# A change to a kernel

A Trainium2 kernel in raw Bass. Each change is traced through the code before it is run; then its result is given, and at the end why.

## The inputs

From the reference program:

~~~python
kernel_name = 'mk_decoder_preln_d1_seqx_r8_5c9738'
~~~

The reference program's inputs, by name, type and shape:

~~~text
x: float32 [4, 512, 128]
ctx_1024: float32 [4, 77, 128]
L0_attn_Wu: float32 [256, 128]
L0_attn_bu: float32 [256]
L0_attn_Wv: float32 [256, 128]
L0_attn_bv: float32 [256]
L0_attn_Wo: float32 [128, 256]
L0_attn_bo: float32 [128]
L0_attn_zero: float32 [8, 1]
L0_attn_pos: float32 [8, 255]
L0_xattn_Wq: float32 [128, 16, 64]
L0_xattn_Wk: float32 [128, 16, 64]
L0_xattn_Wv: float32 [128, 16, 64]
L0_xattn_Wo: float32 [16, 64, 128]
L0_xattn_proj: float32 [128, 64]
L0_ffn_router_w: float32 [8, 128]
L0_ffn_w_gate: float32 [8, 256, 128]
L0_ffn_w_up: float32 [8, 256, 128]
L0_ffn_w_down: float32 [8, 128, 256]
~~~

## The kernel

This version passes the check below. Parts that the changes do not touch are left out, as marked.

~~~python
import concourse.bass as bass
from concourse import mybir
from contextlib import ExitStack
F32 = mybir.dt.float32
F32R = mybir.dt.float32r
BF16 = mybir.dt.bfloat16
I32 = mybir.dt.int32
U32 = mybir.dt.uint32
ALU = mybir.AluOpType
ACT = mybir.ActivationFunctionType
AX = mybir.AxisListType
P = 128
NB = 4
POS = 512
TPB = POS // P
TILES = NB * TPB
D1 = 256
MH, MHD = 8, 32
CTX = 77
H, DH, M = 16, 64, 128
HA = P + 2
G = 4
NG = H // G
UNITS = H // 2
LAG = 3
E, HID = 8, 256
TOKENS = NB * POS
TOPK = 2
CAP = TOKENS
ROW = P + 2
PAD_ROW = E * CAP
BLOCKS = 40
RING = 8
EARLY = 2 * RING
LATE = BLOCKS - EARLY
EBITS = 3
LN_EPS = 1e-5
RMS_EPS = 1e-8
RELU_EPS = 1e-3
RATIO = float(M) ** -0.5
NO_DEST = TOPK * TOKENS
def decoder_kernel(nc, x, ctxT, wuv, bu, bv, woaT, bo, coef, wkv, wqo, projT, router, wgu, wd,
                   out, xs, ys):
    with ExitStack() as ctx:
        def sb(name, shape, dt=F32, stack=ctx):
            return stack.enter_context(nc.sbuf_tensor(name, shape, dt))
        def sem(name):
            return ctx.enter_context(nc.semaphore(name))
        X = sb("X", [P, TILES, P])
# ... lines 50 to 68 left out
        before = sb("before", [P, P], BF16)
# ... lines 70 to 78 left out
            def sa(name, shape, dt=F32):
                return sb(name, shape, dt, first)
# ... lines 81 to 105 left out
            xnT_lo = sa("xnT_lo", [P, POS], F32R)
            v_hist = sa("v_hist", [P, NB, 2, POS])
            u_sb = sa("u_sb", [P, 2, POS])
            ln1 = sa("ln1", [P, 9, TILES])
            p_half = sa("p_half", [P, TILES])
            p_mone = sa("p_mone", [P, TILES])
        V_EPS, RSTD, STD, RMS, INV, SCALE, ONE_RSTD, NEG_SHIFT, SHIFT = range(9)
        wgu_hi = sb("wgu_hi", [P, E, 2 * HID], F32R)
        wgu_lo = sb("wgu_lo", [P, E, 2 * HID], F32R)
        wd_hi = sb("wd_hi", [P, E, HID], F32R)
        wd_lo = sb("wd_lo", [P, E, HID], F32R)
        rows = sb("rows", [P, TOPK, TPB, ROW])
        y3T = sb("y3T", [P, POS])
        l_sub = sb("l_sub", [P, TPB, E])
        l_exp = sb("l_exp", [P, TPB, E])
        l_sum = sb("l_sum", [P, TPB])
        prob = sb("prob", [P, TPB, E])
        top_v = sb("top_v", [P, TPB, 8])
        top_i = sb("top_i", [P, TPB, 8], U32)
        top_f = sb("top_f", [P, TPB, TOPK])
# ... lines 126 to 144 left out
        with ExitStack() as second:
            def sc(name, shape, dt=F32):
                return sb(name, shape, dt, second)
            relu_z = sc("relu_z", [P, 2, POS])
            q = sc("q", [P, 2, POS])
            q_hi = sc("q_hi", [P, 4, POS], F32R)
            q_lo = sc("q_lo", [P, 4, POS], F32R)
            rden = sc("rden", [P, 2, TPB])
            wgu_raw = sc("wgu_raw", [P, 2, 2 * HID])
            wd_raw = sc("wd_raw", [P, 2, HID])
        xb = sb("xb", [P, RING, ROW])
        meta = sb("meta", [P, RING, 2], I32)
        xT_hi = sb("xT_hi", [P, 2, P], F32R)
        xT_lo = sb("xT_lo", [P, 2, P], F32R)
        silu_g = sb("silu_g", [P, 2, HID])
        hid = sb("hid", [P, 2, HID])
        hT_hi = sb("hT_hi", [P, 2, HID], F32R)
        hT_lo = sb("hT_lo", [P, 2, HID], F32R)
        yo = sb("yo", [P, RING, P])
        y_back = sb("y_back", [P, TOPK, NB, POS])
        bank = [ctx.enter_context(nc.psum_tensor(f"bank{i}", [P, POS], F32)) for i in range(2)]
        num = ctx.enter_context(nc.psum_tensor("num", [P, TPB, POS], F32))
        bank += [num[:, i, :] for i in range(4)]
        bank += [ctx.enter_context(nc.psum_tensor(f"bank{i}", [P, POS], F32)) for i in (6, 7)]
        bank = [b if i in (2, 3, 4, 5) else b[:, :] for i, b in enumerate(bank)]
        uv_bank, kv_bank, ks_bank, o_bank, t_bank = bank[0:2], bank[2:4], bank[4:6], bank[6], bank[7]
        fold_bank = uv_bank + ks_bank
        z_bank = bank[0:2]
        ld_x = [sem(f"ld_x{n}") for n in range(NB)]
        ld_proj, ld_wqo, ld_ctx, ld_wuv = map(sem, ("ld_proj", "ld_wqo", "ld_ctx", "ld_wuv"))
        ld_wkv = [sem(f"ld_wkv{g}") for g in range(NG)]
        ld_small, ld_woa = map(sem, ("ld_small", "ld_woa"))
        ld_moe = [sem("ld_moe_even"), sem("ld_moe_odd")]
        filled = sem("filled")
        waits_passed = sem("waits_passed")
        consts = sem("consts")
        stats_done = sem("stats_done")
        moments_done = sem("moments_done")
        ln1_step = sem("ln1_step")
        ctx_hi_done, ctx_lo_done = sem("ctx_hi_done"), sem("ctx_lo_done")
        wuv_hi_done, wuv_lo_done = sem("wuv_hi_done"), sem("wuv_lo_done")
# ... lines 186 to 203 left out
            sem, ("ln3_stats", "ln3_moments", "ln3_step", "y3_done", "y3T_done", "y3_twice"))
        logits_full, exp_done, rank_full = sem("logits_full"), sem("exp_done"), sem("rank_full")
        route = sem("route")
        dest_done, sent = sem("dest_done"), sem("sent")
        moe_hi_done, moe_split = sem("moe_hi_done"), sem("moe_split")
        table_step = sem("table_step")
        ld_xb = [sem(f"ld_xb{j}") for j in range(RING)]
        meta_done, tx_full, xT_hi_done, xT_lo_done = map(sem, ("meta_done", "tx_full", "xT_hi_done", "xT_lo_done"))
        gu_full, silu_done, hid_done = sem("gu_full"), sem("silu_done"), sem("hid_done")
        th_full, hT_hi_done, hT_lo_done = sem("th_full"), sem("hT_hi_done"), sem("hT_lo_done")
        dn_full, yo_done = sem("dn_full"), sem("yo_done")
        y_sent = [sem(f"y_sent{j}") for j in range(RING)]
        ld_y = [sem(f"ld_y{n}") for n in range(NB)]
        add_step = sem("add_step")
        stored = sem("stored")
        block = ctx.enter_context(nc.Block())
        def t_job(kind, n):
            order = [("xn", 0)]
            for m in range(1, NB):
                order += [("xn", m), ("out", m - 1), ("y2", m - 1)]
            order += [("out", NB - 1), ("y2", NB - 1)]
            return order.index((kind, n))
        def split_matmul(ps, a_hi, a_lo, b_hi, b_lo, start=True, stop=True):
            nc.tensor.matmul(ps, a_hi, b_hi, start=start, stop=False)
            nc.tensor.matmul(ps, a_hi, b_lo, start=False, stop=False)
            return nc.tensor.matmul(ps, a_lo, b_hi, start=False, stop=stop)
        def batch(t, n):
            return t[:, n, :] if isinstance(n, int) else t[:, bass.ds(n, 1), :].rearrange("p a c -> p (a c)")
        def tile_of(n, t):
            return X[:, TPB * n + t, :] if isinstance(n, int) else \
                X[:, bass.ds(n * TPB + t, 1), :].rearrange("p a c -> p (a c)")
# ... lines 235 to 238 left out
        FILL_ROWS = xs_blocks.shape[1]
        CONSTS = 16 + RING
        PE_MIXER, PE_OUT, PE_Y2, ACT_Y2, DVE_Y2, POOL_LN2 = 1, 2, 6, 6, 3, 2
        SPLIT = (3, 4, 6, 7, 9, 10, 12, 13)
        DVE_SPLIT = tuple(k - 2 for k in SPLIT)
        POOL_NORM = 3
        SCATTER = (13, 13, 14, 15)
        LATE_LO = (13, 14, 15)
        EARLY_LO = H - len(LATE_LO)
        DVE_NORM = 1
        DVE_ROUTE = (3, 4, 5, 5, 6, 6, 7, 7, 9, 9)
        ACT_Y3 = 6
        ACT_EXP = 8
        PE_Y3, PE_LOGITS, PE_RANKS = 6, 7, 12
        ROUTE_STEPS = 24
        TAKEN_STEP = 16
        FILLS = 3 * 16
        ROWS_EARLY, WORDS_EARLY, ROWS_LATE, WORDS_LATE = 21, 24, 50, 53
        LN1_STEPS = 10
        gu_bank, tx_bank, th_bank, dn_bank = bank[0:2], bank[2], bank[3:5], bank[5]
        def wait_past(eng, semaphore, value):
            if not isinstance(value, int) or value > 0:
                eng.wait_ge(semaphore, value)
        def wait_lo(eng, n, h):
            if h < 0:
                n, h = n - 1, h + H
            if isinstance(n, int) and n < 0:
                return
            if h in LATE_LO:
                eng.wait_ge(q_lo_late, n * len(LATE_LO) + LATE_LO.index(h) + 1)
            else:
                eng.wait_ge(q_lo_done, n * EARLY_LO + h + 1)
        def over_batches(eng, body, end):
            body(0, None)
            with eng.Fori(1, NB - 1) as n:
                body(n, n - 1)
            body(NB - 1, NB - 2)
            end()
        def wait_alone(eng, semaphore, value):
            eng.wait_ge(semaphore, value)
            if not isinstance(value, int):
                eng.sem_inc(waits_passed, 1)
        def pipeline(eng, stages, window=None, beside=None, late=None):
            depth = max(lag for lag, _ in stages)
            def tick(i, j):
                for lag, fn in stages:
                    s = i * RING + (j - lag)
                    if not isinstance(s, int) or 0 <= s < BLOCKS:
                        fn(s, (j - lag) % RING, i + (j - lag) // RING, *((j - lag,) if window else ()))
            for i in range(EARLY // RING):
                if window:
                    window(i)
                for j in range(RING):
                    tick(i, j)
                    for step in (beside or {}).get(i * RING + j, ()):
                        step()
            if late:
                late()
            with eng.Fori(EARLY // RING, BLOCKS // RING) as i:
                if window:
                    window(i)
                for j in range(RING):
                    tick(i, j)
            if window:
                window(BLOCKS // RING)
            for j in range(depth):
                tick(BLOCKS // RING, j)
        @block.sync
        def _(sp):
# ... lines 308 to 312 left out
            sp.dma_start(wuv_sb, wuv).then_inc(ld_wuv, 16)
            for dst, src in ((bias_v[:, :], bv), (bias_u[:, :], bu), (bias_o[:, :], bo), (coef_sb[:, :, :], coef)):
                sp.dma_start(dst, src).then_inc(ld_small, 16)
            sp.dma_start(router_sb[:, :], router).then_inc(ld_small, 16)
            sp.dma_start(woa_sb[:, :, :], woaT).then_inc(ld_woa, 16)
            sp.wait_ge(consts, CONSTS)
            for a in range(0, FILL_ROWS, 43):
                sp.dma_start(xs_blocks[:, a:a + 43, :],
                             pad_row[:, :].unsqueeze(1).broadcast_to([P, 43, ROW])).then_inc(filled, 16)
            sp.wait_ge(wq_lo_done, NG)
            sp.wait_ge(o_full, NB)
            sp.wait_ge(ks_free, UNITS * NB)
            for e in range(E):
                if e >= 2:
                    sp.wait_ge(moe_split, 2 * (e - 1))
                sp.dma_start(wgu_raw[:, e % 2, :], wgu[:, e, :]).then_inc(ld_moe[e % 2], 16)
                sp.dma_start(wd_raw[:, e % 2, :], wd[:, e, :]).then_inc(ld_moe[e % 2], 16)
            sp.wait_ge(table_step, ROWS_EARLY)
            sp.wait_ge(sent, 16 * TOPK * TPB * (NB - 1))
            sp.wait_ge(num_done, NB * H * TPB)
            def load_block(s, j, reused):
                row = sp.value_load(table[0:1, bass.ds(s, 1)], min_val=0, max_val=PAD_ROW)
                if reused:
                    sp.wait_ge(tx_full, s - RING + 1)
                    sp.wait_ge(meta_done, s - RING + 1)
                sp.dma_start(xb[:, j, :], xs[bass.ds(row, P), :]).then_inc(ld_xb[j], 16)
            for j in range(RING):
                load_block(j, j, False)
# ... lines 341 to 361 left out
            def const(ins):
                ins.then_inc(consts, 1)
                made.append(ins)
# ... lines 365 to 413 left out
            def split(dst_hi, dst_lo, src, done, count):
                g.tensor_copy(dst_hi, src).then_inc(done, 1)
                pool.wait_ge(done, count + 1)
                g.tensor_tensor(dst_lo, src, dst_hi, ALU.subtract).then_inc(done, 1)
            pool.wait_ge(ld_woa, 16)
            split(woa_hi[:, :, :], woa_lo[:, :, :], woa_sb[:, :, :], woa_split, 0)
            def ln_rstd(var_ap, step_sem, count):
                g.tensor_scalar(var_eps[:, :], var_ap, LN_EPS, None, ALU.add).then_inc(step_sem, 1)
                pool.wait_ge(step_sem, count + 1)
                g.tensor_tensor(rstd[:, :], var_eps[:, :], p_mhalf[:, 0:TPB], ALU.pow).then_inc(step_sem, 1)
            def ln2(n):
                pool.wait_ge(ln2_moments, TPB * (n + 1))
                ln_rstd(moments_b[:, :, 1], ln2_step, 2 * n)
# ... lines 427 to 448 left out
            def third_norm(m):
                wait_alone(pool, ln3_moments, m * TPB + TPB)
                g.tensor_scalar(var_eps[:, :], moments_b[:, :, 1], LN_EPS, None, ALU.add).then_inc(ln3_step, 1)
                if not isinstance(m, int) or m > 0:
                    wait_alone(pool, sent, m * 16 * TOPK * TPB)
                pool.wait_ge(ln3_step, m * 2 + 1)
                g.tensor_tensor(rstd[:, :], var_eps[:, :], p_mhalf[:, 0:TPB], ALU.pow).then_inc(ln3_step, 1)
                g.tensor_copy(rows[:, :, :, P].bitcast(I32),
                              batch4(dest, m).rearrange("p a k t -> p (a k) t")).then_inc(dest_done, 1)
            def batch4(t, m):
                return t[:, m:m + 1, :, :] if isinstance(m, int) else t[:, bass.ds(m, 1), :, :]
            def scatter(m, t):
                if t == 0:
                    pool.wait_ge(dest_done, m + 1)
                    pool.sem_inc(waits_passed, 1)
                    wait_alone(pool, y3_twice, m + 1)
                    wait_alone(pool, route, m * ROUTE_STEPS + ROUTE_STEPS + 1)
                for k in range(TOPK):
                    g.indirect_dma_start(
                        out=xs, out_offset=bass.IndirectOffsetOnAxis(ap=slot_i[:, t, k:k + 1], axis=0),
                        in_=rows[:, k, t, :], in_offset=None).then_inc(sent, 16)
# ... lines 470 to 483 left out
            def last_routing():
                third_norm(NB - 1)
            over_batches(pool, attention, last_routing)
            def take_meta(s, j, turn):
                wait_alone(pool, ld_xb[j], turn * 16 + 16)
                if not isinstance(s, int) or s >= RING:
                    wait_alone(pool, y_sent[j], turn * 16)
                g.tensor_copy(meta[:, j, :], xb[:, j, P:P + 2].bitcast(I32)).then_inc(meta_done, 1)
            def send(s, j, turn):
                wait_alone(pool, yo_done, s + 1)
                g.indirect_dma_start(
                    out=ys, out_offset=bass.IndirectOffsetOnAxis(ap=meta[:, j, 0:1], axis=0),
                    in_=yo[:, j, :], in_offset=None, bounds_check=NO_DEST - 1, oob_is_err=False).then_inc(y_sent[j], 16)
# ... lines 497 to 499 left out
        def _(act):
# ... lines 501 to 504 left out
            def copy(dst, src, **kw):
                return a.activation(dst, src, ACT.Copy, **kw)
# ... lines 507 to 518 left out
            def y2T_high(n):
                act.wait_ge(t_full, t_job("y2", n) + 1)
                copy(y2T_hi[:, n, :], t_bank).then_inc(y2T_hi_done, 1)
            def mixer_output(n):
                act.wait_ge(o_full, n + 1)
                if n:
                    act.wait_ge(t_full, t_job("out", n - 1) + 1)
                a.activation(outT[:, :], o_bank, ACT.Identity, bias=bias_o[:, 0:1]).then_inc(outT_done, 1)
            def wq_high(g):
                act.wait_ge(wq_full, g + 1)
                copy(feat_hi[:, POS * g:POS * (g + 1)], uv_bank[g % 2], scale=RATIO).then_inc(wq_hi_done, 1)
            for n in range(NB):
                def values(i):
                    f = NG * n + i
                    act.wait_ge(vw_full, f + 1)
                    if f >= 2:
                        act.wait_ge(ks_full, 2 * (f - 1))
                    copy(vw[:, i % 2, :, 0:P], kv_bank[1][0:CTX, :].rearrange("p (h d) -> p h d", h=G)).then_inc(vw_done, 1)
                def kvw_high(u):
                    act.wait_ge(ks_full, UNITS * n + u + 1)
                    copy(kvw_hi[:, n, 2 * HA * u:2 * HA * (u + 1)], ks_bank[u % 2][:, 0:2 * HA]).then_inc(ks_hi_done, 1)
                values(0)
                act.wait_ge(t_full, t_job("xn", n) + 1)
                if n:
                    act.wait_ge(uv_full, 4 * n)
                copy(xnT_hi[:, :], t_bank).then_inc(xnT_hi_done, 1)
                values(1)
                for i in range(4):
# ... lines 547 to 569 left out
                if n:
                    act.wait_ge(o_full, n)
                copy(o_hi[:, :, :], acc[:, n % 2, :, :]).then_inc(o_hi_done, 1)
            wq_high(2)
            wq_high(3)
# ... lines 575 to 577 left out
            def q_high(f, slot):
                act.wait_ge(q_done, f + 1)
                wait_past(act, num_done, (f - 3) * TPB)
                copy(q_hi[:, slot % 4, :], q[:, slot % 2, :]).then_inc(q_hi_done, 1)
            def turned_rows(m):
                act.wait_ge(tb_full, m + 1)
                copy(y3T[:, :], t_bank).then_inc(y3T_done, 1)
            def second_rows(m):
                act.wait_ge(y3_done, m * TPB + TPB)
                copy(rows[:, 1, :, 0:P], rows[:, 0, :, 0:P]).then_inc(y3_twice, 1)
            def exponentials(m):
                act.wait_ge(route, m * ROUTE_STEPS + 3)
                a.activation(l_exp[:, :, :], l_sub[:, :, :], ACT.Exp).then_inc(exp_done, 1)
            def attention(n, m):
                for k in range(H):
                    f = n * H + k
                    act.wait_ge(z_full, f + 1)
                    wait_past(act, q_done, f - 1)
                    a.activation(relu_z[:, k % 2, :], z_bank[k % 2], ACT.Relu).then_inc(relu_done, 1)
                    if k or m is not None:
                        q_high(f - 1, (k - 1) % H)
                    wait_lo(act, n, k - 2)
                    act.wait_ge(relu_done, f + 1)
                    copy(q[:, k % 2, :], relu_z[:, k % 2, :], bias=RELU_EPS).then_inc(q_done, 1)
                    if m is None and k in SPLIT:
                        e = SPLIT.index(k)
                        act.wait_ge(ld_moe[e % 2], 32 * (e // 2 + 1))
                        copy(wgu_hi[:, e, :], wgu_raw[:, e % 2, :]).then_inc(moe_hi_done, 1)
                        copy(wd_hi[:, e, :], wd_raw[:, e % 2, :]).then_inc(moe_hi_done, 1)
                    if m is None and k == PE_MIXER:
                        mixer_output(NB - 1)
                    if m is None and k == ACT_Y2:
                        y2T_high(NB - 1)
                    if m is not None and k == ACT_Y3:
                        turned_rows(m)
                        second_rows(m)
                    if m is not None and k == ACT_EXP:
                        exponentials(m)
            def last_routing():
                q_high(NB * H - 1, H - 1)
            over_batches(act, attention, last_routing)
            a.preload_act_table(ACT.Silu)
            def x_high(s, j, turn):
                act.wait_ge(tx_full, s + 1)
                copy(xT_hi[:, j % 2, :], tx_bank[:, 0:P]).then_inc(xT_hi_done, 1)
            def gate(s, j, turn):
                act.wait_ge(gu_full, s + 1)
                a.activation(silu_g[:, j % 2, :], gu_bank[j % 2][:, 0:HID], ACT.Silu).then_inc(silu_done, 1)
            def h_high(s, j, turn):
                act.wait_ge(th_full, s + 1)
                copy(hT_hi[:, j % 2, :], th_bank[j % 2][:, 0:HID]).then_inc(hT_hi_done, 1)
            def weigh(s, j, turn):
                act.wait_ge(dn_full, s + 1)
                act.wait_ge(meta_done, s + 1)
                a.activation(yo[:, j, :], dn_bank[:, 0:P], ACT.Copy,
                             scale=meta[:, j, 1:2].bitcast(F32)).then_inc(yo_done, 1)
            pipeline(act, [(0, x_high), (1, gate), (2, h_high), (3, weigh)], beside={
                1: [lambda: turned_rows(NB - 1), lambda: second_rows(NB - 1)],
                2: [lambda: a.preload_act_table(ACT.Exp), lambda: exponentials(NB - 1),
                    lambda: a.preload_act_table(ACT.Silu)]})
        @block.vector
        def _(dve):
            v = nc.vector
            def lo(dst, src, hi, scale=1.0, op=ALU.mult):
                return v.scalar_tensor_tensor(dst, src, scale, hi, op, ALU.subtract)
            def first_moments(n):
                dve.wait_ge(ld_x[n], 16)
                for t in range(TPB * n, TPB * (n + 1)):
                    v.bn_stats(stats[:, t, :], X[:, t, :]).then_inc(stats_done, 1)
                dve.wait_ge(stats_done, TPB * (n + 1))
                for t in range(TPB * n, TPB * (n + 1)):
                    v.bn_aggr(moments[:, t, :], stats[:, t, :]).then_inc(moments_done, 1)
            def wk_low(g):
                dve.wait_ge(wk_hi_done, g + 1)
                part = slice(POS * g, POS * (g + 1))
                lo(feat_lo[:, part], fold_bank[g], feat_hi[:, part], RATIO).then_inc(wk_lo_done, 1)
            def wvo_low(g):
                dve.wait_ge(wvo_hi_done, g + 1)
                part = slice(POS * g, POS * (g + 1))
                lo(wvo_lo[:, part], fold_bank[g], wvo_hi[:, part]).then_inc(wvo_lo_done, 1)
            first_moments(0)
            wk_low(0)
# ... lines 660 to 663 left out
            dve.wait_ge(ctx_hi_done, 1)
            lo(ctxT_lo[:, :], ctxT_sb[:, :], ctxT_hi[:, :]).then_inc(ctx_lo_done, 1)
            first_moments(2)
            wvo_low(0)
# ... lines 668 to 671 left out
            dve.wait_ge(wuv_hi_done, 1)
            lo(wuv_lo[:, :], wuv_sb, wuv_hi[:, :]).then_inc(wuv_lo_done, 1)
            dve.wait_ge(ln1_step, LN1_STEPS + 2)
            for t in range(TPB):
                v.tensor_scalar(xn[:, t, :], X[:, t, :], moments[:, t, 0:1], ln1[:, SCALE, t:t + 1],
                                ALU.subtract, ALU.mult).then_inc(xn_done, 1)
            steps = [0]
            def conv(ins):
                steps[0] += 1
                ins.then_inc(conv_step, 1)
            def residual(n):
                dve.wait_ge(t_full, t_job("out", n) + 1)
                dve.wait_ge(shortcut_done, TPB * (n + 1))
                part = X[:, TPB * n:TPB * (n + 1), :].rearrange("p t c -> p (t c)")
                v.tensor_tensor(part, part, t_bank, ALU.add).then_inc(t_free, 1)
                dve.wait_ge(t_free, t_job("out", n) + 1)
                for t in range(TPB):
                    v.bn_stats(stats[:, t, :], X[:, TPB * n + t, :]).then_inc(ln2_stats, 1)
                dve.wait_ge(ln2_stats, TPB * (n + 1))
                for t in range(TPB):
                    v.bn_aggr(moments_b[:, t, :], stats[:, t, :]).then_inc(ln2_moments, 1)
            def second_norm(n):
                dve.wait_ge(ln2_step, 2 * (n + 1))
                for t in range(TPB):
                    v.tensor_scalar(y2[:, t, :], X[:, TPB * n + t, :], moments_b[:, t, 0:1], rstd[:, t:t + 1],
                                    ALU.subtract, ALU.mult).then_inc(y2_done, 1)
            def y2T_low(n):
                dve.wait_ge(y2T_hi_done, n + 1)
                lo(y2T_lo[:, n, :], t_bank, y2T_hi[:, n, :]).then_inc(t_free, 1)
            def wq_low(g):
                dve.wait_ge(wq_hi_done, g + 1)
                part = slice(POS * g, POS * (g + 1))
                lo(feat_lo[:, part], uv_bank[g % 2], feat_hi[:, part], RATIO).then_inc(wq_lo_done, 1)
            for n in range(NB):
                def keys(i):
                    f = NG * n + i
                    dve.wait_ge(kp_full, f + 1)
                    if f >= 2:
                        dve.wait_ge(ks_full, 2 * (f - 1))
                    v.tensor_scalar(kp[:, i % 2, :], kv_bank[0][0:CTX, :], 0.0, RELU_EPS, ALU.max, ALU.add).then_inc(kp_done, 1)
                def kvw_low(u):
                    dve.wait_ge(ks_hi_done, UNITS * n + u + 1)
                    part = slice(2 * HA * u, 2 * HA * (u + 1))
                    lo(kvw_lo[:, n, part], ks_bank[u % 2][:, 0:2 * HA], kvw_hi[:, n, part]).then_inc(ks_free, 1)
                def convolve(m):
                    for j in range(2):
                        if m == n:
                            conv(v.tensor_scalar(acc[:, n % 2, j, :], v_hist[:, 0, j, :], coef_sb[:, j, m:m + 1], None, ALU.mult))
                        else:
                            dve.wait_ge(conv_step, steps[0] - 1)
                            conv(v.scalar_tensor_tensor(acc[:, n % 2, j, :], v_hist[:, n - m, j, :], coef_sb[:, j, m:m + 1],
                                                        acc[:, n % 2, j, :], ALU.mult, ALU.add))
# ... lines 724 to 758 left out
            def over(ap, dim, shape):
                return ap.unsqueeze(dim).broadcast_to(shape)
# ... lines 761 to 764 left out
            def table_steps(first, count, start, stop):
                for make, wait in blocks_table(first, count)[start:stop]:
                    if wait and tcount[0]:
                        dve.wait_ge(table_step, tcount[0])
                    tcount[0] += 1
                    make().then_inc(table_step, 1)
# ... lines 771 to 773 left out
                def tstep(make, wait=True):
                    steps.append((make, wait))
# ... lines 776 to 818 left out
            def weighted_sum(n, h):
                f = n * H + h
                dve.wait_ge(num_done, f * TPB + TPB)
                banks = num[:, 2 * (h % 2):2 * (h % 2) + 2, 0:2 * HA].rearrange("p b (t c) -> p b t c", t=2)
                v.reciprocal(rden[:, h % 2, :].rearrange("p (b t) -> p b t", t=2), banks[:, :, :, P]).then_inc(rden_done, 1)
                wait_past(dve, att_done, f * TPB)
                dve.wait_ge(rden_done, f + 1)
                for t in range(TPB):
                    v.scalar_tensor_tensor(tile_of(n, t), banks[:, t // 2, t % 2, 0:P], rden[:, h % 2, t:t + 1], tile_of(n, t),
                                           ALU.mult, ALU.add).then_inc(att_done, 1)
            def third_moments(m):
                wait_alone(dve, att_done, m * H * TPB + H * TPB)
                for t in range(TPB):
                    v.bn_stats(stats[:, t, :], tile_of(m, t)).then_inc(ln3_stats, 1)
                wait_alone(dve, ln3_stats, m * TPB + TPB)
                for t in range(TPB):
                    v.bn_aggr(moments_b[:, t, :], stats[:, t, :]).then_inc(ln3_moments, 1)
            def third_norm(m):
                dve.wait_ge(ln3_step, m * 2 + 2)
                for t in range(TPB):
                    v.tensor_scalar(rows[:, 0, t, 0:P], tile_of(m, t), moments_b[:, t, 0:1], rstd[:, t:t + 1],
                                    ALU.subtract, ALU.mult).then_inc(y3_done, 1)
            def routing(m):
                count = [0]
                def step(make, wait=True):
                    if wait:
                        wait_alone(dve, route, m * ROUTE_STEPS + count[0] + 1)
                    count[0] += 1
                    make().then_inc(route, 1)
                kk, ke, e3 = [P, TPB, TOPK], [P, TPB, TOPK, E], [P, TPB, E]
                def softmax_start():
                    dve.wait_ge(logits_full, m + 1)
                    step(lambda: v.tensor_reduce(l_max[:, :], logits, AX.X, ALU.max), False)
                    step(lambda: v.tensor_tensor(l_sub[:, :, :], logits, over(l_max[:, :], 2, e3), ALU.subtract))
                def softmax_sum():
                    dve.wait_ge(exp_done, m + 1)
                    step(lambda: v.tensor_reduce(l_sum[:, :], l_exp[:, :, :], AX.X, ALU.add), False)
                    step(lambda: v.reciprocal(l_sum[:, :], l_sum[:, :]))
                def softmax_end():
                    step(lambda: v.tensor_tensor(prob[:, :, :], l_exp[:, :, :], over(l_sum[:, :], 2, e3), ALU.mult))
                def top():
                    for t in range(TPB):
                        step(lambda: v.max(top_v[:, t, :], prob[:, t, :]), t == 0)
                def top_index():
                    for t in range(TPB):
                        step(lambda: v.max_index(top_i[:, t, :], top_v[:, t, :], prob[:, t, :]), t == 0)
                def choose():
                    step(lambda: v.tensor_copy(top_f[:, :, :], top_i[:, :, 0:TOPK]))
                    step(lambda: v.tensor_tensor(chosen[:, :, :, :], over(top_f[:, :, :], 3, ke),
                                                 iota_e[:, :].unsqueeze(1).unsqueeze(1).broadcast_to(ke), ALU.is_equal))
                def take():
                    step(lambda: v.tensor_tensor(taken[:, :, :], chosen[:, :, 0, :], chosen[:, :, 1, :], ALU.add))
                    step(lambda: v.tensor_tensor(w_sum[:, :], top_v[:, :, 0], top_v[:, :, 1], ALU.add), False)
                def weights():
                    step(lambda: v.reciprocal(w_sum[:, :], w_sum[:, :]))
                    step(lambda: v.tensor_tensor(rows[:, :, :, P + 1].rearrange("p k t -> p t k"), top_v[:, :, 0:TOPK],
                                                 over(w_sum[:, :], 2, kk), ALU.mult))
                def slots():
                    dve.wait_ge(rank_full, m + 1)
                    step(lambda: v.tensor_tensor(slot_e[:, :, :], rank, over(base[:, :], 1, e3), ALU.add), False)
                    step(lambda: v.tensor_tensor(slot_k[:, :, :, :], chosen[:, :, :, :], over(slot_e[:, :, :], 2, ke), ALU.mult))
                def places():
                    step(lambda: v.tensor_reduce(slot_f[:, :, :], slot_k[:, :, :, :], AX.X, ALU.add))
                    step(lambda: v.tensor_tensor(base[:, :], base[:, :], total, ALU.add), False)
                    step(lambda: v.tensor_copy(slot_i[:, :, :], slot_f[:, :, :]))
                    assert count[0] == ROUTE_STEPS, count[0]
                return [softmax_start, softmax_sum, softmax_end, top, top_index, choose, take, weights, slots, places]
            def attention(n, m):
# ... lines 887 to 889 left out
                for k in range(H):
                    if k + 2 in LATE_LO:
                        low_part(n, k + 2)
                    if m is None and k == 0:
                        residual(NB - 1)
                    weighted_sum(n, k)
                    if m is None and k == 0:
                        second_norm(NB - 1)
                    if m is None and k == DVE_Y2:
                        y2T_low(NB - 1)
                    if m is None and k in DVE_SPLIT:
                        e = DVE_SPLIT.index(k)
                        dve.wait_ge(moe_hi_done, 2 * e + 2)
                        v.tensor_tensor(wgu_lo[:, e, :], wgu_raw[:, e % 2, :], wgu_hi[:, e, :], ALU.subtract).then_inc(moe_split, 1)
                        v.tensor_tensor(wd_lo[:, e, :], wd_raw[:, e % 2, :], wd_hi[:, e, :], ALU.subtract).then_inc(moe_split, 1)
                    if m is not None:
                        if k == DVE_NORM:
                            third_norm(m)
                        for at, step in steps:
                            if at == k:
                                step()
                        if isinstance(n, int) and k >= H - 6:
                            i = 5 * (k - (H - 6))
                            table_steps(0, EARLY, i, i + 5)
            def low_part(n, h):
                f = n * H + h
                dve.wait_ge(q_hi_done, f + 1)
                wait_past(dve, num_done, (f - 3) * TPB)
                v.tensor_tensor(q_lo[:, h % 4, :], q[:, h % 2, :], q_hi[:, h % 4, :], ALU.subtract).then_inc(q_lo_late, 1)
            def last_routing():
                third_moments(NB - 1)
            over_batches(dve, attention, last_routing)
            def x_low(s, j, turn):
                dve.wait_ge(xT_hi_done, s + 1)
                lo(xT_lo[:, j % 2, :], tx_bank[:, 0:P], xT_hi[:, j % 2, :]).then_inc(xT_lo_done, 1)
            def hidden(s, j, turn):
                dve.wait_ge(silu_done, s + 1)
                v.tensor_tensor(hid[:, j % 2, :], gu_bank[j % 2][:, HID:2 * HID], silu_g[:, j % 2, :], ALU.mult).then_inc(hid_done, 1)
            def h_low(s, j, turn):
                dve.wait_ge(hT_hi_done, s + 1)
                lo(hT_lo[:, j % 2, :], th_bank[j % 2][:, 0:HID], hT_hi[:, j % 2, :]).then_inc(hT_lo_done, 1)
            part = routing(NB - 1)
            pipeline(dve, [(0, x_low), (1, hidden), (2, h_low)], beside={
                0: [lambda: third_norm(NB - 1)], 2: part[0:1], 3: part[1:4], 4: part[4:8], 6: part[8:10],
                **{7 + i: [lambda i=i: table_steps(EARLY, LATE, 8 * i, 8 * i + 8)] for i in range(4)}})
            for n in range(NB):
                dve.wait_ge(ld_y[n], 16 * TOPK)
                part = X[:, TPB * n:TPB * (n + 1), :].rearrange("p t c -> p (t c)")
                for k in range(TOPK):
                    v.tensor_tensor(part, part, y_back[:, k, n, :], ALU.add).then_inc(add_step, 1)
                    if k == 0:
                        dve.wait_ge(add_step, 2 * n + 1)
        @block.tensor
        def _(pe):
            def transposes(dst, srcs):
                for i, src in enumerate(srcs):
                    last = nc.tensor.transpose(dst[:, P * i:P * (i + 1)], src, ident[:, :])
                return last
            pe.wait_ge(ld_proj, 16)
            def project(ps, w, g):
                for h in range(G * g, G * (g + 1)):
                    last = nc.tensor.matmul(ps[:, M * (h % G):M * (h % G + 1)], w[0:DH, h, :], projT_sb[:, :],
                                            start=True, stop=True)
                return last
# ... lines 954 to 957 left out
            for g in range(NG):
                pe.wait_ge(wk_lo_done, g + 1)
                for h in range(G * g, G * (g + 1)):
                    last = nc.tensor.matmul(fold_bank[g][:, P * (h % G):P * (h % G + 1)], wkv_sb[DH:P, h, :],
                                            wqo_sb[DH:P, h, :], start=True, stop=True)
                last.then_inc(wvo_full, 1)
            def turn(kind, n):
                if t_job(kind, n):
                    pe.wait_ge(t_free, t_job(kind, n))
            def out_back(n):
                pe.wait_ge(outT_done, n + 1)
                turn("out", n)
                transposes(t_bank, [outT[:, P * t:P * (t + 1)] for t in range(TPB)]).then_inc(t_full, 1)
            def mixer_out(n):
                pe.wait_ge(o_lo_done, n + 1)
                if n == 0:
                    pe.wait_ge(woa_split, 2)
                else:
                    pe.wait_ge(outT_done, n)
                for j in range(2):
                    last = split_matmul(o_bank, woa_hi[:, j, :], woa_lo[:, j, :], o_hi[:, j, :], o_lo[:, j, :],
                                        start=j == 0, stop=j == 1)
                last.then_inc(o_full, 1)
            def y2_back(n):
                pe.wait_ge(y2_done, TPB * (n + 1))
                turn("y2", n)
                transposes(t_bank, [y2[:, t, :] for t in range(TPB)]).then_inc(t_full, 1)
            for n in range(NB):
                c_hi, c_lo = (c[:, CTX * n:CTX * (n + 1)] for c in (ctxT_hi, ctxT_lo))
                def context(i):
# ... lines 988 to 991 left out
                    if f:
                        pe.wait_ge(kp_done, f)
                    split_matmul(kv_bank[0][0:CTX, :], c_hi, c_lo, feat_hi[:, part], feat_lo[:, part]).then_inc(kp_full, 1)
                    if n == 0:
                        pe.wait_ge(wvo_lo_done, i + 1)
                    if f:
                        pe.wait_ge(vw_done, f)
                    split_matmul(kv_bank[1][0:CTX, :], c_hi, c_lo, wvo_hi[:, part], wvo_lo[:, part]).then_inc(vw_full, 1)
                def kvw(u):
                    job = UNITS * n + u
                    if job >= 2:
                        pe.wait_ge(ks_free, job - 1)
                    pe.wait_ge(kp_done, NG * n + u // 2 + 1)
                    pe.wait_ge(vw_done, NG * n + u // 2 + 1)
                    for i in range(2):
                        h = 2 * (u % 2) + i
                        last = nc.tensor.matmul(ks_bank[u % 2][:, HA * i:HA * (i + 1)], kp[:, (u // 2) % 2, M * h:M * (h + 1)],
                                                vw[:, (u // 2) % 2, h, :], start=True, stop=True)
                    last.then_inc(ks_full, 1)
                if n == 0:
                    pe.wait_ge(ctx_lo_done, 1)
# ... lines 1013 to 1050 left out
            def features(n, h):
                wait_past(pe, relu_done, n * H + h - 1)
                part = slice(M * h, M * (h + 1))
                split_matmul(z_bank[h % 2], feat_hi[:, part], feat_lo[:, part], batch(y2T_hi, n), batch(y2T_lo, n)
                             ).then_inc(z_full, 1)
            def numerators(n, h):
                f = n * H + h
                wait_lo(pe, n, h)
                kh, kl = (batch(k[:, :, HA * h:HA * (h + 1)], n) for k in (kvw_hi, kvw_lo))
                for t in range(TPB):
                    part = slice(P * t, P * (t + 1))
                    if t % 2 == 0:
                        wait_past(pe, att_done, (f - 2) * TPB + t + 2)
                    split_matmul(num[:, 2 * (h % 2) + t // 2, HA * (t % 2):HA * (t % 2 + 1)], q_hi[:, h % 4, part], q_lo[:, h % 4, part], kh, kl).then_inc(num_done, 1)
            def turn_rows(m):
                pe.wait_ge(y3_done, m * TPB + TPB)
                transposes(t_bank, [rows[:, 0, t, 0:P] for t in range(TPB)]).then_inc(tb_full, 1)
            def router_logits(m):
                pe.wait_ge(y3T_done, m + 1)
                pe.wait_ge(route, m * ROUTE_STEPS + 1)
                for t in range(TPB):
                    last = nc.tensor.matmul(o_bank[:, E * t:E * (t + 1)], y3T[:, P * t:P * (t + 1)], router_sb[:, :],
                                            start=t == 0, stop=t == TPB - 1, skip_group_check=True)
                last.then_inc(logits_full, 1)
            def ranks(m):
                pe.wait_ge(route, m * ROUTE_STEPS + TAKEN_STEP + 1)
                nc.tensor.matmul(o_bank[:, 64:64 + TPB * E], before[:, :], taken[:, :, :].rearrange("p t e -> p (t e)"),
                                 start=True, stop=False, skip_group_check=True)
                for t in range(TPB):
                    if t + 1 < TPB:
                        nc.tensor.matmul(o_bank[:, 64 + E * (t + 1):64 + E * TPB].rearrange("p (a e) -> p a e", e=E), ones_bf[:, :],
                                         taken[:, t, :].unsqueeze(1).broadcast_to([P, TPB - 1 - t, E]),
                                         start=False, stop=False, skip_group_check=True)
                    last = nc.tensor.matmul(o_bank[:, 128:128 + E], ones_bf[:, :], taken[:, t, :],
                                            start=False, stop=t == TPB - 1, skip_group_check=True)
                last.then_inc(rank_full, 1)
            def attention(n, m):
                for k in range(H):
# ... lines 1089 to 1106 left out
                            router_logits(m)
                        if k == PE_RANKS:
                            ranks(m)
            def last_routing():
                for h in range(H - LAG, H):
                    numerators(NB - 1, h)
            over_batches(pe, attention, last_routing)
            pe.wait_ge(table_step, WORDS_EARLY)
            pe.wait_ge(att_done, NB * H * TPB)
            pe.wait_ge(moe_split, 2 * E)
            def turn_x(s, j, turn, offset):
                pe.wait_ge(ld_xb[j], turn * 16 + 16)
                wait_past(pe, xT_lo_done, s)
                nc.tensor.transpose(tx_bank[:, 0:P], xb[:, j, 0:P], ident[:, :]).then_inc(tx_full, 1)
            def gate_up(s, j, turn, offset):
                e = expert(offset)
                pe.wait_ge(xT_lo_done, s + 1)
                if not isinstance(s, int) or s >= 2:
                    pe.wait_ge(hid_done, s - 1)
                split_matmul(gu_bank[j % 2], xT_hi[:, j % 2, :], xT_lo[:, j % 2, :], batch_r(wgu_hi, e), batch_r(wgu_lo, e)
                             ).then_inc(gu_full, 1)
            def turn_h(s, j, turn, offset):
                pe.wait_ge(hid_done, s + 1)
                if not isinstance(s, int) or s >= 2:
                    pe.wait_ge(hT_lo_done, s - 1)
                transposes(th_bank[j % 2], [hid[:, j % 2, P * c:P * (c + 1)] for c in range(2)]).then_inc(th_full, 1)
            def down(s, j, turn, offset):
                e = expert(offset)
                pe.wait_ge(hT_lo_done, s + 1)
                wait_past(pe, yo_done, s)
                for c in range(2):
                    part = slice(P * c, P * (c + 1))
                    last = split_matmul(dn_bank[:, 0:P], hT_hi[:, j % 2, part], hT_lo[:, j % 2, part],
                                        wd_hi[:, bass.ds(e, 1), part].rearrange("p a c -> p (a c)"),
                                        wd_lo[:, bass.ds(e, 1), part].rearrange("p a c -> p (a c)"),
                                        start=c == 0, stop=c == 1)
                last.then_inc(dn_full, 1)
            words = []
            def load_experts(i):
                words[:] = [pe.value_load(word_of[0:1, bass.ds(w, 1)]) if not isinstance(w, int) or 0 <= w < BLOCKS // RING
                            else None for w in (i - 1, i)]
            def expert(offset):
                word = words[0] if offset < 0 else words[1]
                return ((word >> (EBITS * (offset % RING))) & (E - 1)).with_bounds(min_val=0, max_val=E - 1)
            def batch_r(t, e):
                return t[:, bass.ds(e, 1), :].rearrange("p a c -> p (a c)")
# ... lines 1153 to 1155 left out
def kernel(**inputs):
# ... lines 1157 to 1179 left out
    for name, a in arrays.items():
        feed["in_" + name] = np.ascontiguousarray(a)
        args.append(nc.dram_tensor("in_" + name, a.shape, F32, kind="ExternalInput").ap())
    out = nc.dram_tensor("out", (NB, POS, P), F32, kind="ExternalOutput").ap()
    dispatched = nc.dram_tensor("dispatched", (PAD_ROW + P, ROW), F32, kind="Internal").ap()
    expert_out = nc.dram_tensor("expert_out", (TOPK * TOKENS, P), F32, kind="Internal").ap()
# ... lines 1186 to 1189 left out
~~~

## The check

Each version is built for the chip and then run in the instruction-level simulator with its race detector on. The run must end, and the outputs must be finite and agree with the reference within bounds. A version can fail by a data race, a semaphore race, a deadlock, NaN or inf, wrong values, a read of memory that it has not written, or a refusal by the build. The simulator fills memory that was never written with NaN and refuses most reads of bytes that still belong to an earlier tile.

## Change 1, to the kernel above

~~~diff
--- before.py
+++ after.py
@@ -112,8 +112,7 @@
         V_EPS, RSTD, STD, RMS, INV, SCALE, ONE_RSTD, NEG_SHIFT, SHIFT = range(9)
         wgu_hi = sb("wgu_hi", [P, E, 2 * HID], F32R)
         wgu_lo = sb("wgu_lo", [P, E, 2 * HID], F32R)
-        wd_hi = sb("wd_hi", [P, E, HID], F32R)
-        wd_lo = sb("wd_lo", [P, E, HID], F32R)
+        wd_sb = sb("wd_sb", [P, E, HID])
         rows = sb("rows", [P, TOPK, TPB, ROW])
         y3T = sb("y3T", [P, POS])
         l_sub = sb("l_sub", [P, TPB, E])
@@ -151,15 +150,13 @@
             q_lo = sc("q_lo", [P, 4, POS], F32R)
             rden = sc("rden", [P, 2, TPB])
             wgu_raw = sc("wgu_raw", [P, 2, 2 * HID])
-            wd_raw = sc("wd_raw", [P, 2, HID])
         xb = sb("xb", [P, RING, ROW])
         meta = sb("meta", [P, RING, 2], I32)
         xT_hi = sb("xT_hi", [P, 2, P], F32R)
         xT_lo = sb("xT_lo", [P, 2, P], F32R)
         silu_g = sb("silu_g", [P, 2, HID])
         hid = sb("hid", [P, 2, HID])
-        hT_hi = sb("hT_hi", [P, 2, HID], F32R)
-        hT_lo = sb("hT_lo", [P, 2, HID], F32R)
+        hT = sb("hT", [P, 2, HID])
         yo = sb("yo", [P, RING, P])
         y_back = sb("y_back", [P, TOPK, NB, POS])
         bank = [ctx.enter_context(nc.psum_tensor(f"bank{i}", [P, POS], F32)) for i in range(2)]
@@ -173,7 +170,7 @@
         ld_x = [sem(f"ld_x{n}") for n in range(NB)]
         ld_proj, ld_wqo, ld_ctx, ld_wuv = map(sem, ("ld_proj", "ld_wqo", "ld_ctx", "ld_wuv"))
         ld_wkv = [sem(f"ld_wkv{g}") for g in range(NG)]
-        ld_small, ld_woa = map(sem, ("ld_small", "ld_woa"))
+        ld_small, ld_woa, ld_wd = map(sem, ("ld_small", "ld_woa", "ld_wd"))
         ld_moe = [sem("ld_moe_even"), sem("ld_moe_odd")]
         filled = sem("filled")
         waits_passed = sem("waits_passed")
@@ -210,7 +207,7 @@
         ld_xb = [sem(f"ld_xb{j}") for j in range(RING)]
         meta_done, tx_full, xT_hi_done, xT_lo_done = map(sem, ("meta_done", "tx_full", "xT_hi_done", "xT_lo_done"))
         gu_full, silu_done, hid_done = sem("gu_full"), sem("silu_done"), sem("hid_done")
-        th_full, hT_hi_done, hT_lo_done = sem("th_full"), sem("hT_hi_done"), sem("hT_lo_done")
+        th_full, hT_done = sem("th_full"), sem("hT_done")
         dn_full, yo_done = sem("dn_full"), sem("yo_done")
         y_sent = [sem(f"y_sent{j}") for j in range(RING)]
         ld_y = [sem(f"ld_y{n}") for n in range(NB)]
@@ -319,14 +316,14 @@
             for a in range(0, FILL_ROWS, 43):
                 sp.dma_start(xs_blocks[:, a:a + 43, :],
                              pad_row[:, :].unsqueeze(1).broadcast_to([P, 43, ROW])).then_inc(filled, 16)
+            sp.dma_start(wd_sb[:, :, :], wd).then_inc(ld_wd, 16)
             sp.wait_ge(wq_lo_done, NG)
             sp.wait_ge(o_full, NB)
             sp.wait_ge(ks_free, UNITS * NB)
             for e in range(E):
                 if e >= 2:
-                    sp.wait_ge(moe_split, 2 * (e - 1))
+                    sp.wait_ge(moe_split, e - 1)
                 sp.dma_start(wgu_raw[:, e % 2, :], wgu[:, e, :]).then_inc(ld_moe[e % 2], 16)
-                sp.dma_start(wd_raw[:, e % 2, :], wd[:, e, :]).then_inc(ld_moe[e % 2], 16)
             sp.wait_ge(table_step, ROWS_EARLY)
             sp.wait_ge(sent, 16 * TOPK * TPB * (NB - 1))
             sp.wait_ge(num_done, NB * H * TPB)
@@ -601,9 +598,8 @@
                     copy(q[:, k % 2, :], relu_z[:, k % 2, :], bias=RELU_EPS).then_inc(q_done, 1)
                     if m is None and k in SPLIT:
                         e = SPLIT.index(k)
-                        act.wait_ge(ld_moe[e % 2], 32 * (e // 2 + 1))
+                        act.wait_ge(ld_moe[e % 2], 16 * (e // 2 + 1))
                         copy(wgu_hi[:, e, :], wgu_raw[:, e % 2, :]).then_inc(moe_hi_done, 1)
-                        copy(wd_hi[:, e, :], wd_raw[:, e % 2, :]).then_inc(moe_hi_done, 1)
                     if m is None and k == PE_MIXER:
                         mixer_output(NB - 1)
                     if m is None and k == ACT_Y2:
@@ -623,15 +619,15 @@
             def gate(s, j, turn):
                 act.wait_ge(gu_full, s + 1)
                 a.activation(silu_g[:, j % 2, :], gu_bank[j % 2][:, 0:HID], ACT.Silu).then_inc(silu_done, 1)
-            def h_high(s, j, turn):
+            def keep_hT(s, j, turn):
                 act.wait_ge(th_full, s + 1)
-                copy(hT_hi[:, j % 2, :], th_bank[j % 2][:, 0:HID]).then_inc(hT_hi_done, 1)
+                copy(hT[:, j % 2, :], th_bank[j % 2][:, 0:HID]).then_inc(hT_done, 1)
             def weigh(s, j, turn):
                 act.wait_ge(dn_full, s + 1)
                 act.wait_ge(meta_done, s + 1)
                 a.activation(yo[:, j, :], dn_bank[:, 0:P], ACT.Copy,
                              scale=meta[:, j, 1:2].bitcast(F32)).then_inc(yo_done, 1)
-            pipeline(act, [(0, x_high), (1, gate), (2, h_high), (3, weigh)], beside={
+            pipeline(act, [(0, x_high), (1, gate), (2, keep_hT), (3, weigh)], beside={
                 1: [lambda: turned_rows(NB - 1), lambda: second_rows(NB - 1)],
                 2: [lambda: a.preload_act_table(ACT.Exp), lambda: exponentials(NB - 1),
                     lambda: a.preload_act_table(ACT.Silu)]})
@@ -899,9 +895,8 @@
                         y2T_low(NB - 1)
                     if m is None and k in DVE_SPLIT:
                         e = DVE_SPLIT.index(k)
-                        dve.wait_ge(moe_hi_done, 2 * e + 2)
+                        dve.wait_ge(moe_hi_done, e + 1)
                         v.tensor_tensor(wgu_lo[:, e, :], wgu_raw[:, e % 2, :], wgu_hi[:, e, :], ALU.subtract).then_inc(moe_split, 1)
-                        v.tensor_tensor(wd_lo[:, e, :], wd_raw[:, e % 2, :], wd_hi[:, e, :], ALU.subtract).then_inc(moe_split, 1)
                     if m is not None:
                         if k == DVE_NORM:
                             third_norm(m)
@@ -925,11 +920,8 @@
             def hidden(s, j, turn):
                 dve.wait_ge(silu_done, s + 1)
                 v.tensor_tensor(hid[:, j % 2, :], gu_bank[j % 2][:, HID:2 * HID], silu_g[:, j % 2, :], ALU.mult).then_inc(hid_done, 1)
-            def h_low(s, j, turn):
-                dve.wait_ge(hT_hi_done, s + 1)
-                lo(hT_lo[:, j % 2, :], th_bank[j % 2][:, 0:HID], hT_hi[:, j % 2, :]).then_inc(hT_lo_done, 1)
             part = routing(NB - 1)
-            pipeline(dve, [(0, x_low), (1, hidden), (2, h_low)], beside={
+            pipeline(dve, [(0, x_low), (1, hidden)], beside={
                 0: [lambda: third_norm(NB - 1)], 2: part[0:1], 3: part[1:4], 4: part[4:8], 6: part[8:10],
                 **{7 + i: [lambda i=i: table_steps(EARLY, LATE, 8 * i, 8 * i + 8)] for i in range(4)}})
             for n in range(NB):
@@ -1113,7 +1105,8 @@
             over_batches(pe, attention, last_routing)
             pe.wait_ge(table_step, WORDS_EARLY)
             pe.wait_ge(att_done, NB * H * TPB)
-            pe.wait_ge(moe_split, 2 * E)
+            pe.wait_ge(moe_split, E)
+            pe.wait_ge(ld_wd, 16)
             def turn_x(s, j, turn, offset):
                 pe.wait_ge(ld_xb[j], turn * 16 + 16)
                 wait_past(pe, xT_lo_done, s)
@@ -1128,18 +1121,17 @@
             def turn_h(s, j, turn, offset):
                 pe.wait_ge(hid_done, s + 1)
                 if not isinstance(s, int) or s >= 2:
-                    pe.wait_ge(hT_lo_done, s - 1)
+                    pe.wait_ge(hT_done, s - 1)
                 transposes(th_bank[j % 2], [hid[:, j % 2, P * c:P * (c + 1)] for c in range(2)]).then_inc(th_full, 1)
             def down(s, j, turn, offset):
                 e = expert(offset)
-                pe.wait_ge(hT_lo_done, s + 1)
+                pe.wait_ge(hT_done, s + 1)
                 wait_past(pe, yo_done, s)
                 for c in range(2):
                     part = slice(P * c, P * (c + 1))
-                    last = split_matmul(dn_bank[:, 0:P], hT_hi[:, j % 2, part], hT_lo[:, j % 2, part],
-                                        wd_hi[:, bass.ds(e, 1), part].rearrange("p a c -> p (a c)"),
-                                        wd_lo[:, bass.ds(e, 1), part].rearrange("p a c -> p (a c)"),
-                                        start=c == 0, stop=c == 1)
+                    last = nc.tensor.matmul(dn_bank[:, 0:P], hT[:, j % 2, part],
+                                            wd_sb[:, bass.ds(e, 1), part].rearrange("p a c -> p (a c)"),
+                                            start=c == 0, stop=c == 1)
                 last.then_inc(dn_full, 1)
             words = []
             def load_experts(i):
~~~

### Trace

1. The diff, hunk by hunk.
 - Tensors: `wd_hi` and `wd_lo` (F32R, [P, 8, 256] each) become one F32 `wd_sb`. `wd_raw` leaves `second`. `hT_hi`/`hT_lo` become one F32 `hT` [P, 2, 256].
 - Semaphores: `ld_wd` is new; `hT_done` replaces `hT_hi_done` and `hT_lo_done`.
 - SP: a DMA `wd_sb[:, :, :]` from `wd` is added after the pad fills. The `wd_raw` DMA goes; the `moe_split` wait becomes `e - 1`.
 - ACT: the `ld_moe` wait becomes `16 * (e // 2 + 1)`; the `wd_hi` copy goes; `h_high` becomes `keep_hT`.
 - DVE: the `moe_hi_done` wait becomes `e + 1`; the `wd_lo` subtract goes; stage `h_low` goes.
 - PE: waits `moe_split >= E` and `ld_wd >= 16`; `turn_h` and `down` wait on `hT_done`; `down` runs two fp32 matmuls, into `dn_bank` = bank 5.

2. Split counts. For e=0 and e=1 one DMA each raises `ld_moe[0]` and `ld_moe[1]` to 16, and ACT waits for 16. For e=2, SP waits `moe_split >= 1`, raised by DVE's `wgu_lo[:, 0, :]` subtract, which waited `moe_hi_done >= 1`. Both readers of `wgu_raw[:, 0, :]` are then done, and ACT's wait at 16 has passed before the second +16 begins. For e=4, `moe_split >= 3` means e=2 is split. For e=7, the wait is 6 and e=5 is split; ACT waits 64 on the odd semaphore, which receives 4 × 16. The final `moe_split >= E` is 8 increments out of 8. These counts agree.

3. Removed stage `h_low`: which waits go with it? It made DVE wait `hT_hi_done >= s + 1`, which also showed that `turn_h(s)` had read `hid`. Now `hidden(s)` overwrites `hid[:, s % 2, :]`, last read by `turn_h(s-2)`. It waits `silu_done >= s + 1`. ACT's `gate(s)` is at tick s+1, and `keep_hT(s-2)`, with `act.wait_ge(th_full, s - 1)`, is at tick s. For s=2: ACT waits `th_full >= 1` at tick 2, then runs `gate(2)` at tick 3, then DVE runs `hidden(2)`. For s=20 it is 19 before `gate(20)`; for s=39 it is 38. ACT's earlier wait closes this overwrite.

4. `hT` and `th_bank`. `turn_h(s)` waits `hT_done >= s - 1`, so `keep_hT(s-2)` has read bank 3 + s%2. `keep_hT(s)` overwrites `hT[:, s % 2, :]`, read by `down(s-2)`. ACT's `weigh(s-2)` is at tick s+1 and waits `dn_full >= s - 1`, one tick before `keep_hT(s)` at s+2. `down(s)` waits `hT_done >= s + 1`, so the bytes exist under the new name. No gap is left there.

5. DVE drain and neighbours. `depth` falls from 2 to 1. The drain runs `tick(5, 0)`: lag 0 gives s=40, skipped, and lag 1 gives s=39, so `hidden` covers 0 to 39. The `beside` keys lie in ticks 0 to 10, within `EARLY` = 16. At tick 2 ACT waits for route progress that DVE makes in `part[0:1]`, after `x_low(2)` and `hidden(1)`; `keep_hT(0)` needs only PE. Removing a stage adds no wait, so no cycle arises from it.

6. Operands of `down`. `hT` and `wd_sb` are both F32, 128 partitions, with 128 stationary columns and 128 moving columns. c=0 starts the group in bank 5 and c=1 stops it, writing `dn_bank[:, 0:P]`, 512 bytes of one 2 KiB bank. Other printed matmuls use plain F32 operands, such as the `wkv_sb` by `wqo_sb` fold. The register-selected slice keeps the form of `wd_hi`'s. `wait_past(pe, yo_done, s)` still protects bank 5 from `weigh(s-1)`. Replacing three split products by fp32 operands gives no reason for larger error.

7. The new DMA. Who holds the bytes of `wd_sb` when it is issued? `sa` allocates on `first`, and `V_EPS, ... = range(9)` stands at the outer indentation after that block, so the tensors of `first` have been released. `wgu_hi`, `wgu_lo` and `wd_sb` are the next three allocations. With addresses taken again from where `first` began, they occupy 0 to 16 KiB, 16 to 32 KiB and 32 to 40 KiB per partition past that base.

8. Is address reuse really in play, and does `first` reach 32 KiB? The passing SP code holds its first load into second-phase staging behind `sp.wait_ge(wq_lo_done, NG)`, `sp.wait_ge(o_full, NB)` and `sp.wait_ge(ks_free, UNITS * NB)`. These three mark the end of the mixer and context phase and are not needed to produce `wgu`. Likewise `xb`, allocated after `second`, is loaded only after `num_done` reaches its final count. Both guards fit reused memory.
 The printed tail of `first` is `xnT_lo` 2 KiB, `v_hist` 4 × 2 × 512 × 4 = 16 KiB, `u_sb` 4 KiB and under 1 KiB of small tensors, about 22.7 KiB, preceded by more `first` tensors in lines left out. The phase also uses `wkv_sb`, `wqo_sb`, `wvo_hi` and `wvo_lo`, each about 8 KiB by its indexing, besides `kp`, `vw` and `acc`. Where each is declared is left out. A `first` well over 40 KiB is probable, and then 32 to 40 KiB falls on phase-1 storage.

9. What orders the DMA against those tensors? Before it SP waits only at `sp.wait_ge(consts, CONSTS)`, a count of constant setup, and does not await the completion of the fill DMAs. The waits on `wq_lo_done`, `o_full` and `ks_free` come after the new line in the same stream. So the 8 KiB per partition lands while PE folds weights, ACT makes `xnT_hi` and `vw`, and DVE convolves from `v_hist`. If the overlapped tensor is itself loaded by an earlier SP DMA, queue position does not help: the Trainium skill's DMA page says that two DMAs on one engine or queue are not ordered and only a completion semaphore orders them. If it is written by an engine, that engine never waits on `ld_wd`; only PE does, after all attention.
 The old `wd_hi` was written by ACT after `ld_moe`, which lay behind SP's three waits. That protection left with the hunk. The suspicion is not closed by any printed line.

10. The readers of `wd_sb` are themselves ordered: `pe.wait_ge(ld_wd, 16)` precedes the expert pipeline and one DMA supplies the 16. That covers the read side only; a later phase-1 write could also damage the weights. The declared sizes shrink on net, by 8 + 2 + 2 KiB, so room is no concern.

11. Weighing. Counts, the pipeline, the drain and operands hold. The early load of `wd_sb` conflicts with first-phase tensors at the same addresses, with no semaphore between them, on every schedule. The race detector should report an unordered write before wrong values could be compared at the end. The remaining doubt is the exact layout of `first`, since lines 81 to 105 are left out. The forecast is a data race on SBUF between the `wd_sb` DMA and phase-1 accesses.

Verdict before the run: it fails with a data race (chance of passing: 7 in 100).

### Result

The version failed with a data race.

~~~text
RaceCondition: Single-core race (core 0)
WRITE(wd_sb) without proper synchronization with prior op WRITE(wqo_sb) that updates ld_wqo to 16, but this WRITE only waited on ld_wqo >= 0. Both are SDMA packets (numbered per (queue, engine) ring, over the whole run, in the order their producers registered them): prior is packets on HWDGE queue of SP (qSPDynamicHW) engines 0,1,2,3,4,5,6,7,8,9,10,11,12,13,14,15 (#6 on engine 0); current is packets on HWDGE queue of SP (qSPDynamicHW) engines 0,1,2,3,4,5,6,7,8,9,10,11,12,13,14,15 (#17 on engine 0): same ring (engine 0), but no packet from #6 up to (not including) #17 carries DMB or WB, and a b [cut]
Prior Instruction I-58 :  SP DMACopy out=[dt.float32@wqo_sb_set:[[2048, 128], [1, 2048]]] in=[dt.float32@in_wqo_set:[[2048, 128], [1, 2048]]] queue=qSPDynamicHW mode=Copy oob_is_err=True cce_op=AluOpType.bypass single_packet=False ant_dge_precooked=True  update:S[ld_wqo]+=16
Current Instruction I-70 :  SP DMACopy out=[dt.float32@wd_sb_set:[[2048, 128], [1, 2048]]] in=[dt.float32@in_wd_set:[[2048, 128], [1, 2048]]] queue=qSPDynamicHW mode=Copy oob_is_err=True cce_op=AluOpType.bypass single_packet=False ant_dge_precooked=True  update:S[ld_wd]+=16
~~~

## Trying a fix

Step 9 found it. The message names the overlapped tensor: the write of `wd_sb` (#17) waits on `ld_wqo >= 0`, although that of `wqo_sb` (#6) raises it to 16; its text is cut. Repair: issue the load behind SP's first-phase waits, here also behind `moe_split`.

~~~diff
--- before.py
+++ after.py
@@ -317,5 +317,4 @@
                 sp.dma_start(xs_blocks[:, a:a + 43, :],
                              pad_row[:, :].unsqueeze(1).broadcast_to([P, 43, ROW])).then_inc(filled, 16)
-            sp.dma_start(wd_sb[:, :, :], wd).then_inc(ld_wd, 16)
             sp.wait_ge(wq_lo_done, NG)
             sp.wait_ge(o_full, NB)
@@ -325,4 +324,5 @@
                     sp.wait_ge(moe_split, e - 1)
                 sp.dma_start(wgu_raw[:, e % 2, :], wgu[:, e, :]).then_inc(ld_moe[e % 2], 16)
+            sp.dma_start(wd_sb[:, :, :], wd).then_inc(ld_wd, 16)
             sp.wait_ge(table_step, ROWS_EARLY)
             sp.wait_ge(sent, 16 * TOPK * TPB * (NB - 1))
~~~

`wq_lo_done` follows the folds that read `wqo_sb`, and the loop's last `moe_split >= 6` follows `residual(NB - 1)`, which waits for all `shortcut_done`. PE's `ld_wd` wait stays satisfiable, because SP needs nothing of the expert pipeline before the load. The main risk is hidden: later tensors such as `relu_z` and `q` now begin 8 KiB lower and may meet a first-phase tensor declared in left-out lines. That keeps the chance below certainty. Chance of passing: 80 in 100.

The patched version passed the check.

The run confirms that the later load removes the fault and that the 8 KiB shift feared in the forecast trips nothing the check sees; the patched version was not run on a chip. The forecast's "follows the folds that read `wqo_sb`" rests partly on left-out lines. The patch cures the fault but adds more order than the three waits give: `moe_split` makes `wd_sb` wait for six splits. Directly after the `ks_free` wait is another place, by the chain below.

## Why change 1 failed

The deciding rule, in the message and the Trainium skill's DMA page, is that queue position does not order two DMA writes; a completion semaphore does. In the passing kernel ACT wrote `wd_hi` after `ld_moe`, and those loads stood behind SP's three waits.

The fold's read of `wqo_sb[DH:P, h, :]` leads through `wvo_full`, the `wvo` split, `vw_full`, `vw_done` and `ks_full` to `ks_free`. A chip can be harmed: either load may land last, and `wd` may replace `wqo` before the fold reads it (not run).

The trace in hindsight. The forecast was right. Step 7 found the reused storage and step 9 the missing order, including the case that occurred: an overlapped tensor "loaded by an earlier SP DMA". Steps 7 and 9 decide the case, and both hold.

Step 8's size for `first` rested on left-out declarations; the result settles that `wqo_sb` overlaps `wd_sb`. Step 9's picture of the load landing "while PE folds weights", and its list of SP's earlier waits, rested on timing not shown and left-out SP lines; the message confirms only that no wait on `ld_wqo` came first. The split counts and the shortened pipeline of steps 2 to 5 also stand in the patched version, which passed.

To carry over. When a load is hoisted into a buffer allocated after an earlier stack closes, find the last writers and readers of the reused bytes and check that the new write is ordered after them, by a wait on their completion or on something that itself follows it. For an earlier DMA write, an earlier place on the same DMA queue is no such order.
